# A change to a kernel

A Trainium2 kernel in Tile. Each change is traced through the code before it is run; then its result is given, and at the end why.

## The inputs

From the reference program:

~~~python
kernel_name = 'mk_recurrent_d1_jaxref_r8_b58ba0'
_drawn_inputs = setup_inputs
def setup_inputs(seed: int=0):
    np.random.seed(seed)
    _w = jnp.asarray
    def _L0_attn_setup():
        import jax, jax.numpy as jnp
        import numpy as np
        EMBED_DIM = 256
        NUM_HEADS = 32
        HEAD_DIM = EMBED_DIM // NUM_HEADS
        BATCH = 2
        SEQ_LEN = 256
        key = jax.random.key(seed)
        ks = jax.random.split(key, 5)
        scale = 1.0 / np.sqrt(EMBED_DIM)
        x = jax.random.normal(ks[0], (BATCH, SEQ_LEN, EMBED_DIM), dtype=jnp.float32)
        Wq = jax.random.normal(ks[1], (EMBED_DIM, EMBED_DIM), dtype=jnp.float32) * scale
        Wk = jax.random.normal(ks[2], (EMBED_DIM, EMBED_DIM), dtype=jnp.float32) * scale
        Wv = jax.random.normal(ks[3], (EMBED_DIM, EMBED_DIM), dtype=jnp.float32) * scale
        Wo = jax.random.normal(ks[4], (EMBED_DIM, EMBED_DIM), dtype=jnp.float32) * scale
        return {'x': x, 'Wq': Wq, 'Wk': Wk, 'Wv': Wv, 'Wo': Wo}
    _L0_attn_in = _L0_attn_setup()
    def _L0_ffn_setup():
        import jax, jax.numpy as jnp
        import numpy as np
        N_GROUP = 8
        TOPK_GROUP = 3
        TOP_K = 6
        ROUTED_SCALE = 1.0
        key = jax.random.key(seed)
        ks = jax.random.split(key, 8)
        B, S, H, I, E = (2, 256, 256, 128, 32)
        SI = 2 * I
        s = 0.02
        return {'hidden_states': jax.random.normal(ks[0], (B, S, H), jnp.float32), 'gate_weight': jax.random.normal(ks[1], (E, H), jnp.float32) * s, 'w1': jax.random.normal(ks[2], (E, I, H), jnp.float32) * s, 'w2': jax.random.normal(ks[3], (E, H, I), jnp.float32) * s, 'w3': jax.random.normal(ks[4], (E, I, H), jnp.float32) * s, 'sw1': jax.random.normal(ks[5], (SI, H), jnp.float32) * s, 'sw2': jax.random.normal(ks[6], (H, SI), jnp.float32) * s, 'sw3': jax.random.normal(ks[7], (SI, H), jnp.float32) * s}
    _L0_ffn_in = _L0_ffn_setup()
    _d = {'L0_attn_x': _L0_attn_in['x'], 'L0_attn_Wq': _L0_attn_in['Wq'], 'L0_attn_Wk': _L0_attn_in['Wk'], 'L0_attn_Wv': _L0_attn_in['Wv'], 'L0_attn_Wo': _L0_attn_in['Wo'], 'L0_ffn_gate_weight': _L0_ffn_in['gate_weight'], 'L0_ffn_w1': _L0_ffn_in['w1'], 'L0_ffn_w2': _L0_ffn_in['w2'], 'L0_ffn_w3': _L0_ffn_in['w3'], 'L0_ffn_sw1': _L0_ffn_in['sw1'], 'L0_ffn_sw2': _L0_ffn_in['sw2'], 'L0_ffn_sw3': _L0_ffn_in['sw3']}
    _x0 = _d['L0_attn_x']
    _d['L0_attn_x'] = jax.random.normal(jax.random.fold_in(jax.random.key(seed), 1), (8, 512, 256), dtype=_x0.dtype)
    del _x0
    return _d
def setup_inputs(seed=0):
    import zlib
    import numpy as np
    out = dict(_drawn_inputs(seed))
    spreads = {}
    factors = {'L0_attn_Wq': 7.196,
     'L0_attn_Wk': 7.267,
     'L0_attn_Wv': 7.167,
     'L0_attn_Wo': 7.189,
     'L0_ffn_gate_weight': 8.0,
     'L0_ffn_w1': 8.0,
     'L0_ffn_w2': 8.0,
     'L0_ffn_w3': 8.0,
     'L0_ffn_sw1': 7.606,
     'L0_ffn_sw2': 7.551,
     'L0_ffn_sw3': 7.53}
    for name, (base, spread) in spreads.items():
        noise = np.random.default_rng([zlib.crc32(name.encode()), seed]).standard_normal(out[name].shape)
        drawn = base * np.exp(spread * noise) if base else spread * noise
        out[name] = jnp.asarray(drawn.astype(out[name].dtype))
    for name, factor in factors.items():
        out[name] = (out[name] * factor).astype(out[name].dtype)
    return out
~~~

## The kernel

This version passes the check below.

~~~python
import itertools
import math
from contextlib import ExitStack
import concourse.bass as bass
import concourse.tile as tile
from concourse import mybir
from concourse._compat import with_exitstack
from concourse.bass import ds
from concourse.masks import make_identity
F32 = mybir.dt.float32
F16 = mybir.dt.float16
I32 = mybir.dt.int32
AF = mybir.ActivationFunctionType
ALU = mybir.AluOpType
AX = mybir.AxisListType
PSUM = bass.MemoryType.PSUM
MARKS = {}
PROXY = lambda e: e
def mark(i, label):
    MARKS[i.ins.name] = label
    return i
DRAM = bass.MemoryType.DRAM
P = 128
H = 256
T = 4096
NE = 32
NG = 8
K = 6
GT = 4
NGRP = T // (P * GT)
BLOCKS = [1, 1, 2, 2, 1, 1]
CAPS = [128, 128, 256, 256, 128, 128]
LOW = [48, 48, 128, 128, 48, 48]
SIZE = [128, 256, 256]
BUF = [0, 1, 2, 1, 0, 2]
LIVE = 5
NDVE = 2
PLAN = """
x0 s n0 x1 z0 r0 n1@0 x2 W4@0 z1 r1 n2@0 W8@0 A g0 x3 r2 n3 g1 z2 z3 W20 B u16 L
r3 g2 u16 x4 g3 n4 a0 r4 c0 u2 c0 u2 c0 u2 c0 u2 g4 a1 x5 n5 r5 c1 u2 c1 u2 c1 u2 c1 u2 g5 u16
a2 c2 u2 c2 u2 c2 u2 c2 u2 a3 x6 n6 r6 c3 u2 c3 u2 c3 u2 c3 u2 g6 x7 n7 r7 g7 u16
a4 c4 u2 c4 u2 c4 u2 c4 u2 a5 c5 u2 c5 u2 c5 u2 c5 u2 u99 a6 a7
"""
NGT = 8
BIG = 262144.0
NEG = -1.0e30
LOWEST = -3.0e38
MARK = 3.0e38
WS = 16.0
IWS = 1.0 / 16.0
HS = 1.0 / 256.0
GS = 0.25
SM = 16.0 / math.sqrt(8.0)
TRIPLE = ((0, 0), (0, 1), (1, 0))
@with_exitstack
def moe_attention_kernel(ctx: ExitStack, tc: tile.TileContext, x, gate, wall, sw13, sw2, aw, out):
    nc = tc.nc
    V, A, G, PE, SP = map(PROXY, (nc.vector, nc.scalar, nc.gpsimd, nc.tensor, nc.sync))
    NB = len(BLOCKS)
    first = [sum(BLOCKS[:b]) for b in range(NB)]
    const = ctx.enter_context(tc.tile_pool(name="const", bufs=1))
    dram = ctx.enter_context(tc.tile_pool(name="dram", bufs=1, space=DRAM))
    def ct(shape, dtype, name):
        return const.tile(shape, dtype, tag=name, name=name)
    ident = ct([P, P], F16, "ident")
    tri = ct([P, P], F16, "tri")
    ones = ct([P, P], F16, "ones")
    mhalf = ct([P, 2], F32, "mhalf")
    base = ct([P, NB, NE], F16, "base")
    lim = ct([P, NB, NE], F16, "lim")
    flag = ct([P, NB], F32, "flag")
    gw = ct([P, 2, 2, NE], F16, "gw")
    AW = ct([P, 2, 4, 2, H], F16, "AW")
    Wh = [ct([P, 2, 768], F16, f"W{e}") for e in range(NE)]
    SW = ct([P, 2, 1024], F16, "SW")
    SW2 = ct([P, 2, 512], F16, "SW2")
    wk = ct([P, NGRP, GT, K], F32, "wk")
    gidx = ct([P, NGRP, GT, K], I32, "gidx")
    gdat = ct([P, GT, 16], F32, "gdat")
    edat = ct([P, GT, 34], F32, "edat")
    xs = [dram.tile([NE * n, 512], F16, name=f"xs{i}") for i, n in enumerate(SIZE)]
    xs = [xs[i] for i in BUF]
    ys = [dram.tile([NE * CAPS[b], H], F32, name=f"ys{b}") for b in range(NB)]
    comb = dram.tile([NGRP, P, GT, NE], F32, name="comb")
    psA = ctx.enter_context(tc.tile_pool(name="psA", bufs=2, space=PSUM))
    psY = ctx.enter_context(tc.tile_pool(name="psY", bufs=2, space=PSUM))
    psB = ctx.enter_context(tc.tile_pool(name="psB", bufs=4, space=PSUM))
    def bg(shape, dtype, name):
        return psB.tile(shape, dtype, tag="bg", name=name)
    main = ExitStack()
    moe = main.enter_context(tc.tile_pool(name="moe", bufs=2))
    live = main.enter_context(tc.tile_pool(name="live", bufs=LIVE))
    ep = main.enter_context(tc.tile_pool(name="ep", bufs=2))
    rp = main.enter_context(tc.tile_pool(name="route", bufs=1))
    start = ExitStack()
    wp = start.enter_context(tc.tile_pool(name="start", bufs=3))
    make_identity(nc, ident)
    V.memset(ones, 1.0)
    V.memset(tri, 1.0)
    G.affine_select(out=tri, in_=tri, compare_op=ALU.is_gt, fill=0.0, base=0, pattern=[[1, P]], channel_multiplier=-1)
    V.memset(mhalf, -0.5)
    V.memset(flag, 0.0)
    V.memset(gdat, LOWEST)
    V.memset(edat, LOWEST)
    bi = rp.tile([P, NE], I32, name="bi")
    G.iota(bi, pattern=[[1, NE]], base=0, channel_multiplier=0)
    for b in range(NB):
        V.tensor_scalar(base[:, b, :], bi, CAPS[b] / P, None, ALU.mult)
        V.tensor_scalar(lim[:, b, :], bi, 1.0, float(CAPS[b]), ALU.add, ALU.mult)
    zero = Wh[NE - 1][:, 1, :512]
    V.memset(zero, 0.0)
    def split(hi, lo, src, scale):
        A.activation(hi, src, AF.Copy, scale=scale)
        V.scalar_tensor_tensor(lo, src, scale, hi, ALU.mult, ALU.subtract)
    def zero_rows(b, eng, e0=0):
        n = CAPS[b] - LOW[b]
        v = xs[b][: NE * CAPS[b], :].rearrange("(e r) f -> r e f", e=NE)
        for q in range(e0, NE, 4):
            mark(eng.dma_start(v[LOW[b] :, q : q + 4, :], zero[:n].unsqueeze(1).to_broadcast([n, 4, 512])), f"Z{b}")
    def load_small():
        g32 = wp.tile([P, 2, NE], F32, tag="wst", name="g32")
        SP.dma_start(g32, gate)
        split(gw[:, 0], gw[:, 1], g32, WS)
    XS, xnT, M = {}, {}, {}
    def raw(g):
        return xnT[g].rearrange("p a b -> p (a b)").bitcast(F32).rearrange("p (t h) -> p t h", t=GT)
    def norm(g):
        xsg = ep.tile([P, GT, 512], F16, tag="XS", name=f"XS{g}", bufs=3)
        XS[g] = xsg
        xt = raw(g)
        mv = rp.tile([P, GT, 2], F32, tag="mv", name="mv", bufs=2)
        rs = rp.tile([P, GT], F32, tag="rs", name="rs", bufs=2)
        nb = rp.tile([P, GT], F32, tag="nb", name="nb", bufs=2)
        for h in range(2) if g == 0 else [None]:
            ts = range(GT) if h is None else range(h * 2, h * 2 + 2)
            part = slice(ts[0], ts[-1] + 1)
            for t in ts:
                st = rp.tile([P, 6], F32, tag="st", name="st", bufs=2)
                mark(V.bn_stats(st, xt[:, t, :]), f"N{g}")
                V.bn_aggr(mv[:, t, :], st)
            V.tensor_scalar(rs[:, part], mv[:, part, 1], 1e-5, None, ALU.add)
            if h is None:
                inverse_root(rs)
            else:
                G.tensor_tensor(rs[:, part], rs[:, part], mhalf, ALU.pow)
            V.scalar_tensor_tensor(nb[:, part], mv[:, part, 0], -1.0, rs[:, part], ALU.mult, ALU.mult)
            for t in ts:
                A.activation(xsg[:, t, :H], xt[:, t, :], AF.Identity, bias=nb[:, t : t + 1], scale=rs[:, t : t + 1])
                xn = rp.tile([P, H], F32, tag="xn", name="xn", bufs=2)
                if g < NDVE:
                    V.tensor_scalar(xn, xt[:, t, :], rs[:, t : t + 1], nb[:, t : t + 1], ALU.mult, ALU.add)
                else:
                    A.activation(xn, xt[:, t, :], AF.Identity, bias=nb[:, t : t + 1], scale=rs[:, t : t + 1])
                V.tensor_tensor(xsg[:, t, H:], xn, xsg[:, t, :H], ALU.subtract)
    def inverse_root(v):
        y = rp.tile([P, GT], F32, tag="iy", name="iy")
        a = rp.tile([P, GT], F32, tag="ia", name="ia")
        bits = y.bitcast(I32)
        V.tensor_scalar(bits, v.bitcast(I32), 1, None, ALU.logical_shift_right)
        V.tensor_scalar(bits, bits, -1.0, float(0x5F3759DF), ALU.mult, ALU.add)
        for i in range(3):
            V.tensor_tensor(a, y, y, ALU.mult)
            V.scalar_tensor_tensor(a, a, -0.5, v, ALU.mult, ALU.mult)
            V.scalar_tensor_tensor(v if i == 2 else y, a, 1.5, y, ALU.add, ALU.mult)
    def load_x(g, n):
        xnT[g] = live.tile([P, 4, 512], F16, tag="xnT", name=f"xnT{g}")
        xt = raw(g)
        for t in range(0, GT, n):
            r = (g * GT + t) * P
            mark(SP.dma_start(xt[:, t : t + n, :], x[r : r + n * P, :].rearrange("(t p) h -> p t h", p=P)), f"X{g}")
    SEL = {}
    def route(b, g):
        gi = g - first[b]
        xsg = XS[g]
        for h in range(2):
            tp = bg([P, 4, 256], F16, f"tp{g}_{h}")
            for t in range(2):
                for c in range(4):
                    PE.transpose(tp[:, c, t * P : t * P + P], xsg[:, h * 2 + t, c * P : c * P + P], ident)
            moved = A.copy(xnT[g][:, :, h * 256 : h * 256 + 256], tp)
        lp = bg([P, GT, NE], F32, f"lp{g}")
        for t in range(GT):
            n = 0
            for c in range(2):
                for xh, wh in TRIPLE:
                    PE.matmul(lp[:, t, :], xnT[g][:, xh * 2 + c, t * P : t * P + P], gw[:, wh, c, :], start=(n == 0), stop=(n == 5))
                    n += 1
        V.tensor_reduce(gdat[:, :, :NG], lp.rearrange("p t (g i) -> p t g i", g=NG), AX.X, ALU.max)
        m8 = rp.tile([P, GT, 8], F32, tag="m8", name="m8")
        gsel = rp.tile([P, GT, 16], F32, tag="sel", name="gsel")
        nmx = ep.tile([P, GT], F32, tag="nmx", name="nmx", bufs=LIVE)
        lg = ep.tile([P, GT, NE], F32, tag="lg", name="lg", bufs=LIVE)
        A.copy(lg, lp)
        for t in range(GT):
            V.max(m8[:, t, :], gdat[:, t, :NG])
        V.tensor_scalar(nmx, m8[:, :, 0], -IWS, None, ALU.mult)
        V.memset(m8[:, :, 3:], LOWEST)
        for t in range(GT):
            V.match_replace(gsel[:, t, :], m8[:, t, :], gdat[:, t, :], MARK)
        pen = rp.tile([P, GT, NG], F32, tag="pen", name="pen")
        V.tensor_scalar(pen, gsel[:, :, :NG], 1e38, NEG, ALU.is_lt, ALU.mult)
        V.tensor_tensor(
            edat[:, :, :NE].rearrange("p t (g i) -> p t g i", g=NG),
            lp.rearrange("p t (g i) -> p t g i", g=NG),
            pen.unsqueeze(3).to_broadcast([P, GT, NG, NE // NG]),
            ALU.add,
        )
        e8 = rp.tile([P, GT, 8], F32, tag="e8", name="e8")
        esel = rp.tile([P, GT, 34], F32, tag="sel", name="esel")
        for t in range(GT):
            V.max(e8[:, t, :], edat[:, t, :NE])
        V.memset(e8[:, :, K:], LOWEST)
        for t in range(GT):
            V.match_replace(esel[:, t, :], e8[:, t, :], edat[:, t, :], MARK)
        S = ep.tile([P, GT, NE], F16, tag="S", name=f"S{g}", bufs=LIVE)
        SEL[g] = S
        V.tensor_scalar(S, esel[:, :, :NE], 1e38, None, ALU.is_gt)
        rk = bg([P, GT, NE], F32, f"rk{g}")
        done = [base[:, b, :]] + [SEL[q][:, t, :] for q in range(first[b], g) for t in range(GT)]
        for t in range(GT):
            PE.matmul(rk[:, t, :], tri, S[:, t, :], start=True, stop=False)
            for n, s in enumerate(done):
                PE.matmul(rk[:, t, :], ones, s, start=False, stop=(n == len(done) - 1))
            done.append(S[:, t, :])
        cap = CAPS[b]
        pos = ep.tile([P, GT, NE], F32, tag="pos", name="pos", bufs=LIVE)
        V.scalar_tensor_tensor(pos, rk, 1.0, S, ALU.add, ALU.mult)
        beyond = rp.tile([P, GT, NE], F32, tag="sel", name="beyond")
        V.tensor_tensor(beyond, pos, lim[:, b, :].unsqueeze(1).to_broadcast([P, GT, NE]), ALU.is_gt)
        V.scalar_tensor_tensor(pos, beyond, BIG, pos, ALU.mult, ALU.add)
        p8 = ep.tile([P, GT, 8], F32, tag="p8", name="p8", bufs=LIVE)
        for t in range(GT):
            mark(V.max(p8[:, t, :], pos[:, t, :]), f"R{g}")
        six = ep.tile([P, GT, K], I32, tag="six", name=f"six{g}")
        V.tensor_scalar(six, p8[:, :, :K], -1.0, None, ALU.add)
        ANCHOR[g] = moved.ins, V.tensor_scalar(gidx[:, g], p8[:, :, :K], -1.0, float(NE * cap - 1), ALU.add, ALU.min).ins
        scat = []
        for t in range(GT):
            for k in range(K):
                i = G.indirect_dma_start(
                    out=xs[b][:], out_offset=bass.IndirectOffsetOnAxis(ap=six[:, t, k : k + 1], axis=0),
                    in_=xsg[:, t, :], in_offset=None, bounds_check=NE * cap - 1, oob_is_err=False,
                )
                scat.append(mark(i, f'S{g}'))
        for n, i in enumerate(scat):
            for q in SCAT.setdefault(b, []) + scat[:n]:
                tc.declare_no_dep(i.ins, q.ins, reason="each scatter writes rows of its own")
        SCAT[b] += scat
        if gi == BLOCKS[b] - 1:
            cn = bg([P, NE], F32, f"cn{b}")
            todo = [(SEL[q], t) for q in range(first[b], g + 1) for t in range(GT)]
            for n, (s, t) in enumerate(todo):
                PE.matmul(cn, ones, s[:, t, :], start=(n == 0), stop=(n == len(todo) - 1))
            V.tensor_reduce(flag[:, b : b + 1], cn, AX.X, ALU.max)
            V.tensor_scalar(flag[:, b : b + 1], flag[:, b : b + 1], float(cap), None, ALU.is_gt)
        WEIGH[g] = lg, nmx, S, pos, p8
    def weigh_exp(g, after):
        lg, nmx, S, pos, p8 = WEIGH[g]
        z = rp.tile([P, GT], F32, tag="z", name="z", bufs=2)
        with tc.issue_after(after):
            for t in range(GT):
                A.activation(lg[:, t, :], lg[:, t, :], AF.Exp, bias=nmx[:, t : t + 1], scale=IWS, accum_out=z[:, t : t + 1])
        WEIGH[g] = lg, z, S, pos, p8
    def weigh(g):
        ex, z, S, pos, p8 = WEIGH.pop(g)
        zs = rp.tile([P, GT], F32, tag="zs", name="zs")
        V.tensor_tensor(ex, ex, S, ALU.mult)
        V.tensor_reduce(zs, ex, AX.X, ALU.add)
        V.scalar_tensor_tensor(z, z, 1e-20, zs, ALU.mult, ALU.add)
        V.reciprocal(z, z)
        V.tensor_tensor(ex, ex, z.unsqueeze(2).to_broadcast([P, GT, NE]), ALU.mult)
        SP.dma_start(comb[g], ex)
        for t in range(GT):
            eq = rp.tile([P, K, NE], F32, tag="eq", name="eq")
            V.tensor_tensor(
                eq, pos[:, t, :].unsqueeze(1).to_broadcast([P, K, NE]), p8[:, t, :K].unsqueeze(2).to_broadcast([P, K, NE]), ALU.is_equal
            )
            V.tensor_tensor(eq, eq, ex[:, t, :].unsqueeze(1).to_broadcast([P, K, NE]), ALU.mult)
            V.tensor_reduce(wk[:, g, t, :], eq, AX.X, ALU.add)
    SCAT, WEIGH, ANCHOR = {}, {}, {}
    XL = {}
    WL = {}
    def attention_weights():
        for i in range(4):
            t32 = wp.tile([P, 2, H], F32, tag="wst", name=f"aw{i}")
            SP.dma_start(t32, aw[:, i])
            split(AW[:, 0, i], AW[:, 1, i], t32, 1.0)
    def shared_weights():
        for i in range(2):
            t32 = wp.tile([P, 512], F32, tag="wst", name=f"sw{i}")
            SP.dma_start(t32, sw13[:, i])
            split(SW[:, 0, i * 512 : i * 512 + 512], SW[:, 1, i * 512 : i * 512 + 512], t32, WS)
        t32 = wp.tile([P, 512], F32, tag="wst", name="sw2")
        SP.dma_start(t32, sw2)
        split(SW2[:, 0], SW2[:, 1], t32, WS)
    def expert_weights(e):
        w32 = wp.tile([P, 768], F32, tag="wst", name=f"w{e}")
        WL[e] = mark(SP.dma_start(w32, wall[:, e]), f'W')
        split(Wh[e][:, 0], Wh[e][:, 1], w32, WS)
    def product(dst, lhs, rhs):
        for m in range(2):
            n = 0
            for c in range(2):
                for a, b in TRIPLE:
                    PE.matmul(dst[:, m, :], lhs(a, c, m), rhs(b, c), start=(n == 0), stop=(n == 5))
                    n += 1
    def gram(g):
        M[g] = live.tile([P, 2, 2, H], F16, tag="M", name=f"M{g}")
        xsg = XS[g]
        ps = bg([P, 2, H], F32, f"G{g}")
        for m in range(2):
            n = 0
            for t in range(GT):
                for a, b in TRIPLE:
                    PE.matmul(ps[:, m, :], xsg[:, t, a * H + m * P : a * H + m * P + P], xsg[:, t, b * H : b * H + H], start=(n == 0), stop=(n == 11))
                    n += 1
        split(M[g][:, 0], M[g][:, 1], ps, GS)
    def attention(g):
        gm = M[g]
        def hl(name):
            return ep.tile([P, 2, 2, H], F16, tag="hl", name=name, bufs=1)
        ps = bg([P, 2, H], F32, f"T{g}")
        product(ps, lambda a, c, m: gm[:, a, c, m * P : m * P + P], lambda b, c: AW[:, b, 1, c, :])
        t1 = hl("t1")
        split(t1[:, 0], t1[:, 1], ps, GS)
        ps = bg([P, 2, H], F32, f"S{g}")
        product(ps, lambda a, c, m: AW[:, a, 0, c, m * P : m * P + P], lambda b, c: t1[:, b, c, :])
        mx = rp.tile([P, 2], F32, tag="mx", name="mx")
        mark(V.tensor_reduce(mx, ps, AX.X, ALU.max), f'A{g}')
        V.tensor_scalar(mx, mx, -SM, None, ALU.mult)
        sm = rp.tile([P, 2], F32, tag="sm", name="sm")
        for m in range(2):
            last = A.activation(ps[:, m, :], ps[:, m, :], AF.Exp, bias=mx[:, m : m + 1], scale=SM, accum_out=sm[:, m : m + 1])
        weigh_exp(g, last.ins)
        V.reciprocal(sm, sm)
        am = hl("am")
        for m in range(2):
            A.activation(am[:, 0, m, :], ps[:, m, :], AF.Copy, scale=sm[:, m : m + 1])
            V.scalar_tensor_tensor(am[:, 1, m, :], ps[:, m, :], sm[:, m : m + 1], am[:, 0, m, :], ALU.mult, ALU.subtract)
        ps = bg([P, 2, H], F32, f"U{g}")
        product(ps, lambda a, c, m: am[:, a, c, m * P : m * P + P], lambda b, c: AW[:, b, 3, c, :])
        um = hl("um")
        split(um[:, 0], um[:, 1], ps, 1.0)
        ps = bg([P, 2, H], F32, f"M{g}")
        product(ps, lambda a, c, m: AW[:, a, 2, c, m * P : m * P + P], lambda b, c: um[:, b, c, :])
        split(M[g][:, 0], M[g][:, 1], ps, 1.0)
    def layer1(ps1, ps3, w, xt):
        for m, ps in ((0, ps1), (1, ps3)):
            i = 0
            for c in range(2):
                for a, b in TRIPLE:
                    PE.matmul(ps, w(a, c, m), xt(b, c), start=(i == 0), stop=(i == 5))
                    i += 1
    def gated(pool, ps1, ps3, n, hi, lo, tag, bufs):
        s = pool.tile([P, n], F32, tag=tag, name="s", bufs=bufs)
        A.activation(s, ps1, AF.Silu, scale=IWS)
        h = pool.tile([P, n], F32, tag=tag, name="h", bufs=bufs)
        V.scalar_tensor_tensor(h, ps3, HS, s, ALU.mult, ALU.mult)
        A.copy(hi, h)
        V.tensor_tensor(lo, h, hi, ALU.subtract)
    def unit(b, u):
        cap = CAPS[b]
        ws = [Wh[(u * 256 + j * P) // cap] for j in range(2)]
        rows = slice(u * 256, u * 256 + 256)
        xt = moe.tile([P, 4, 256], F16, tag="xt", name=f"xt{b}_{u}", bufs=3)
        mark(SP.dma_start_transpose(out=xt[:], in_=xs[b][rows, :]), f"T{b}")
        ps = psA.tile([P, 2, 256], F32, tag="a", name=f"a{b}_{u}")
        for o in range(0, 256, cap):
            w = ws[o // P]
            layer1(
                ps[:, 0, o : o + cap], ps[:, 1, o : o + cap],
                lambda a, c, m: w[:, a, c * 256 + m * P : c * 256 + m * P + P],
                lambda a, c: xt[:, a * 2 + c, o : o + cap],
            )
        hh = moe.tile([P, 2, 256], F16, tag="hh", name="hh")
        gated(moe, ps[:, 0, :], ps[:, 1, :], 256, hh[:, 0, :], hh[:, 1, :], "m", 4)
        py = psY.tile([P, 2, H], F32, tag="y", name=f"y{b}_{u}")
        for j in range(2):
            for n, (a, q) in enumerate(TRIPLE):
                PE.matmul(py[:, j, :], hh[:, a, j * P : j * P + P], ws[j][:, q, 512:], start=(n == 0), stop=(n == 2))
        yt = moe.tile([P, 2, H], F32, tag="yt", name="yt")
        mark(A.copy(yt, py), f"Y{b}")
        SP.dma_start(ys[b][rows, :].rearrange("(j p) h -> p j h", p=P), yt)
    def shared(pool, xt, name):
        sh = pool.tile([P, 2, 2, 512], F16, tag="sh", name=f"sh{name}", bufs=1)
        for j in range(2):
            p1 = bg([P, 512], F32, f"s1{name}_{j}")
            p3 = bg([P, 512], F32, f"s3{name}_{j}")
            layer1(p1, p3, lambda a, c, m: SW[:, a, c * 512 + m * 256 + j * P : c * 512 + m * 256 + j * P + P], lambda a, c: xt[:, a * 2 + c, :])
            gated(pool, p1, p3, 512, sh[:, j, 0, :], sh[:, j, 1, :], "g", 2)
        return sh
    def outer(ps, xt, sh, m, t):
        n = 0
        for j in range(2):
            for a, q in TRIPLE:
                PE.matmul(ps[:, 0, :], sh[:, j, a, t * P : t * P + P], SW2[:, q, j * H : j * H + H], start=(n == 0), stop=(n == 5))
                n += 1
        n = 0
        for c in range(2):
            for a, q in TRIPLE:
                PE.matmul(ps[:, 1, :], xt[:, a * 2 + c, t * P : t * P + P], m[:, q, c, :], start=(n == 0), stop=(n == 5))
                n += 1
    def combine(b, g):
        sh = shared(late, xnT[g], f"c{g}")
        for t in range(GT):
            r = (g * GT + t) * P
            xr = late.tile([P, H], F32, tag="xr", name=f"xr{g}_{t}", bufs=3)
            SP.dma_start(xr, x[r : r + P, :])
            gt = []
            for k in range(K):
                gk = late.tile([P, H], F32, tag="gt", name=f"gt{g}_{t}_{k}", bufs=NGT)
                mark(G.indirect_dma_start(
                    out=gk[:], out_offset=None, in_=ys[b][:],
                    in_offset=bass.IndirectOffsetOnAxis(ap=gidx[:, g, t, k : k + 1], axis=0),
                ), f"G{g}")
                gt.append(gk)
            ps = bg([P, 2, H], F32, f"o{g}_{t}")
            outer(ps, xnT[g], sh, M[g], t)
            acc = late.tile([P, H], F32, tag="acc", name="acc", bufs=2)
            prev = ps[:, 0, :]
            for k in range(K):
                V.scalar_tensor_tensor(acc, gt[k], wk[:, g, t, k : k + 1], prev, ALU.mult, ALU.add)
                prev = acc
            finish(acc, ps, xr)
            SP.dma_start(out[r : r + P, :], xr)
            yield
    def finish(acc, ps, xr):
        A.activation(acc, acc, AF.Silu)
        V.tensor_tensor(acc, acc, ps[:, 1, :], ALU.mult)
        V.tensor_tensor(xr, acc, xr, ALU.add)
    of = [b for b in range(NB) for _ in range(BLOCKS[b])]
    work = iter([(b, u) for b in range(NB) for u in range(NE * CAPS[b] // 256)])
    experts = iter(range(NE))
    open_ = {}
    late = None
    def emit(what, n):
        nonlocal late
        if what == "x":
            load_x(n, 1 if n == 0 else 2 if n == 1 else 4)
        elif what == "s":
            load_small()
        elif what == "n":
            norm(n)
        elif what == "z":
            zero_rows(n, SP, NE // 2 if n == 3 else 0)
        elif what == "r":
            route(of[n], n)
        elif what == "k":
            weigh(n)
        elif what == "g":
            gram(n)
        elif what == "a":
            attention(n)
            weigh(n)
        elif what == "W":
            for e in itertools.islice(experts, n):
                expert_weights(e)
        elif what == "A":
            attention_weights()
        elif what == "B":
            shared_weights()
        elif what == "L":
            start.close()
            late = main.enter_context(tc.tile_pool(name="late", bufs=2))
        elif what == "u":
            for b, u in itertools.islice(work, n):
                unit(b, u)
        elif what == "c":
            if n not in open_:
                open_[n] = combine(of[n], n)
            next(open_[n])
    for step in PLAN.split():
        step, _, behind = step.partition("@")
        with ExitStack() as st:
            if behind:
                for i in ANCHOR[int(behind)]:
                    st.enter_context(tc.issue_after(i))
            emit(step[0], int(step[1:] or 0))
    for b, u in work:
        unit(b, u)
    for g in range(NGRP):
        for _ in open_.pop(g, None) or combine(of[g], g):
            pass
    main.close()
_INS = ["x", "gate", "wall", "sw13", "sw2", "aw"]
def kernel(**inputs):
    import numpy as _np
    import concourse.bacc as _bacc
    import concourse.tile as _tile
    from concourse import mybir as _mybir
    from concourse.bass_utils import run_bass_kernel_spmd as _run
    g = {k: _np.asarray(v) for k, v in inputs.items()}
    x = _np.ascontiguousarray(g["L0_attn_x"]).reshape(T, H)
    def chunks(w):
        return w.reshape(2, P, -1).transpose(1, 0, 2)
    gate = chunks(g["L0_ffn_gate_weight"].T)
    w1 = g["L0_ffn_w1"].transpose(2, 0, 1).reshape(2, P, NE, P)
    w3 = g["L0_ffn_w3"].transpose(2, 0, 1).reshape(2, P, NE, P)
    w13 = _np.stack([w1, w3], axis=0).transpose(2, 3, 1, 0, 4).reshape(P, NE, 512)
    w2 = g["L0_ffn_w2"].transpose(2, 0, 1)
    wall = _np.concatenate([w13, w2], axis=2)
    s1, s3 = chunks(g["L0_ffn_sw1"].T), chunks(g["L0_ffn_sw3"].T)
    sw13 = _np.concatenate([s1, s3], axis=2)
    sw2 = chunks(g["L0_ffn_sw2"].T).reshape(P, 512)
    aw = _np.stack([chunks(g["L0_attn_Wq"]), chunks(g["L0_attn_Wk"]), chunks(g["L0_attn_Wv"].T), chunks(g["L0_attn_Wo"])], axis=1)
    data = dict(x=x, gate=gate, wall=wall, sw13=sw13, sw2=sw2, aw=aw)
    nc = _bacc.Bacc("TRN2", target_bir_lowering=False, num_devices=1)
    arrays, args = {}, []
    for name in _INS:
        a = _np.ascontiguousarray(data[name])
        arrays[f"in_{name}"] = a
        args.append(nc.dram_tensor(f"in_{name}", a.shape, _mybir.dt.from_np(a.dtype), kind="ExternalInput").ap())
    o = nc.dram_tensor("out_0", (T, H), F32, kind="ExternalOutput").ap()
    with _tile.TileContext(nc, schedule_with_timeline_sim=True) as tc:
        moe_attention_kernel(tc, *args, o)
    r = _run(nc, [arrays], core_ids=[0])
    return r.results[0]["out_0"].reshape(8, 512, H)
~~~

## The check

Each version is built for the chip and then run in the instruction-level simulator with its race detector on. The run must end, and the outputs must be finite and agree with the reference within bounds. A version can fail by a data race, a semaphore race, a deadlock, NaN or inf, wrong values, a read of memory that it has not written, or a refusal by the build. The simulator fills memory that was never written with NaN and refuses most reads of bytes that still belong to an earlier tile. Tile gives a tile its slot at its first write; tiles of one tag take their slots in the order in which the code first writes them, while other ready work may be reordered; a deadlock over slots is found when the kernel is built.

## Change 1, to the kernel above

~~~diff
--- before.py
+++ after.py
@@ -37,11 +37,14 @@
 NDVE = 2
 PLAN = """
 x0 s n0 x1 z0 r0 n1@0 x2 W4@0 z1 r1 n2@0 W8@0 A g0 x3 r2 n3 g1 z2 z3 W20 B u16 L
-r3 g2 u16 x4 g3 n4 a0 r4 c0 u2 c0 u2 c0 u2 c0 u2 g4 a1 x5 n5 r5 c1 u2 c1 u2 c1 u2 c1 u2 g5 u16
-a2 c2 u2 c2 u2 c2 u2 c2 u2 a3 x6 n6 r6 c3 u2 c3 u2 c3 u2 c3 u2 g6 x7 n7 r7 g7 u16
-a4 c4 u2 c4 u2 c4 u2 c4 u2 a5 c5 u2 c5 u2 c5 u2 c5 u2 u99 a6 a7
+r3 g2 u16 x4 g3 n4 a0 k0 r4 c0 u2 c0 u2 c0 u2 c0 u2 g4 a1 k1 x5 n5 r5 c1 u2 c1 u2 c1 u2 c1 u2 g5 u16
+a2 c2 u2 c2 u2 c2 u2 c2 u2 a3 k3 x6 n6 r6 c3 u2 c3 u2 c3 u2 c3 u2 g6 x7 n7 r7 g7 u16
+a4 c4 u2 c4 u2 c4 u2 c4 u2 a5 k5 c5 u2 c5 u2 c5 u2 c5 u2 u99 a6 k6 a7 k7
 """
 NGT = 8
+NSH = 1
+NPA = 2
+NPY = 1
 BIG = 262144.0
 NEG = -1.0e30
 LOWEST = -3.0e38
@@ -82,9 +85,9 @@
     xs = [xs[i] for i in BUF]
     ys = [dram.tile([NE * CAPS[b], H], F32, name=f"ys{b}") for b in range(NB)]
     comb = dram.tile([NGRP, P, GT, NE], F32, name="comb")
-    psA = ctx.enter_context(tc.tile_pool(name="psA", bufs=2, space=PSUM))
-    psY = ctx.enter_context(tc.tile_pool(name="psY", bufs=2, space=PSUM))
-    psB = ctx.enter_context(tc.tile_pool(name="psB", bufs=4, space=PSUM))
+    psA = ctx.enter_context(tc.tile_pool(name="psA", bufs=NPA, space=PSUM))
+    psY = ctx.enter_context(tc.tile_pool(name="psY", bufs=NPY, space=PSUM))
+    psB = ctx.enter_context(tc.tile_pool(name="psB", bufs=8 - NPA - NPY, space=PSUM))
     def bg(shape, dtype, name):
         return psB.tile(shape, dtype, tag="bg", name=name)
     main = ExitStack()
@@ -107,13 +110,14 @@
     for b in range(NB):
         V.tensor_scalar(base[:, b, :], bi, CAPS[b] / P, None, ALU.mult)
         V.tensor_scalar(lim[:, b, :], bi, 1.0, float(CAPS[b]), ALU.add, ALU.mult)
-    zero = Wh[NE - 1][:, 1, :512]
-    V.memset(zero, 0.0)
+    ZERO = Wh[NE - 1][:, 1, :512]
+    V.memset(ZERO, 0.0)
     def split(hi, lo, src, scale):
         A.activation(hi, src, AF.Copy, scale=scale)
         V.scalar_tensor_tensor(lo, src, scale, hi, ALU.mult, ALU.subtract)
     def zero_rows(b, eng, e0=0):
         n = CAPS[b] - LOW[b]
+        zero = ZERO
         v = xs[b][: NE * CAPS[b], :].rearrange("(e r) f -> r e f", e=NE)
         for q in range(e0, NE, 4):
             mark(eng.dma_start(v[LOW[b] :, q : q + 4, :], zero[:n].unsqueeze(1).to_broadcast([n, 4, 512])), f"Z{b}")
@@ -278,7 +282,7 @@
             V.tensor_tensor(eq, eq, ex[:, t, :].unsqueeze(1).to_broadcast([P, K, NE]), ALU.mult)
             V.tensor_reduce(wk[:, g, t, :], eq, AX.X, ALU.add)
     SCAT, WEIGH, ANCHOR = {}, {}, {}
-    XL = {}
+    SH = {}
     WL = {}
     def attention_weights():
         for i in range(4):
@@ -382,7 +386,7 @@
         mark(A.copy(yt, py), f"Y{b}")
         SP.dma_start(ys[b][rows, :].rearrange("(j p) h -> p j h", p=P), yt)
     def shared(pool, xt, name):
-        sh = pool.tile([P, 2, 2, 512], F16, tag="sh", name=f"sh{name}", bufs=1)
+        sh = pool.tile([P, 2, 2, 512], F16, tag="sh", name=f"sh{name}", bufs=NSH)
         for j in range(2):
             p1 = bg([P, 512], F32, f"s1{name}_{j}")
             p3 = bg([P, 512], F32, f"s3{name}_{j}")
@@ -401,7 +405,7 @@
                 PE.matmul(ps[:, 1, :], xt[:, a * 2 + c, t * P : t * P + P], m[:, q, c, :], start=(n == 0), stop=(n == 5))
                 n += 1
     def combine(b, g):
-        sh = shared(late, xnT[g], f"c{g}")
+        sh = SH.get(g) or shared(late, xnT[g], f"c{g}")
         for t in range(GT):
             r = (g * GT + t) * P
             xr = late.tile([P, H], F32, tag="xr", name=f"xr{g}_{t}", bufs=3)
@@ -445,13 +449,14 @@
             zero_rows(n, SP, NE // 2 if n == 3 else 0)
         elif what == "r":
             route(of[n], n)
-        elif what == "k":
-            weigh(n)
         elif what == "g":
             gram(n)
         elif what == "a":
             attention(n)
+        elif what == "k":
             weigh(n)
+        elif what == "h":
+            SH[n] = shared(late, xnT[n], f"c{n}")
         elif what == "W":
             for e in itertools.islice(experts, n):
                 expert_weights(e)
@@ -478,6 +483,9 @@
             emit(step[0], int(step[1:] or 0))
     for b, u in work:
         unit(b, u)
+    for g in list(WEIGH):
+        if len(WEIGH[g][1].shape) and g in WEIGH:
+            weigh(g)
     for g in range(NGRP):
         for _ in open_.pop(g, None) or combine(of[g], g):
             pass
~~~

### Trace

1. The diff, hunk by hunk.
   - PLAN gains `k0 k1 k3 k5 k6 k7` after the matching `a` steps; NSH=1, NPA=2, NPY=1 are new names.
   - PSUM pools: psA 2 slots, psY 2 to 1, psB 4 to 8-2-1=5.
   - `zero` becomes `ZERO`, with a local alias in `zero_rows`.
   - `XL` becomes `SH`; tag "sh" takes bufs=NSH=1.
   - `combine` takes `SH.get(g) or shared(...)`.
   - `emit`: "a" only calls `attention(n)`, "k" calls `weigh(n)`, "h" fills `SH`.
   - After the unit loop, a new loop weighs every key left in WEIGH. This touches wk, comb, and the tags "z", "zs", "eq", "lg", "nmx", "S", "pos", "p8".

2. PSUM pools. Each psA and psY tile is [P, 2, 256] F32 = 2048 bytes, one bank. The largest "bg" tiles are [P, 2, 256] or [P, 512] F32, or [P, 4, 256] F16, all 2048 bytes. The sum is 2+1+5 = 8 banks, and the Trainium skill's page "PSUM — Partial Sum Buffer" gives 8 banks per partition. It fits exactly.

3. Does one psY slot block? In `unit`, py is written by six matmuls and read by `A.copy(yt, py)`; nothing else holds it. The next py waits for that copy, which needs only a yt slot, freed by the store of an earlier yt. No cycle there.

4. The `ZERO` rename. `V.memset(ZERO, 0.0)` writes Wh[31][:, 1, :512]; `zero_rows` reads `zero = ZERO`. The readers z0..z3 stand before the last `split` into Wh[31]: W4+W8+W20 = 32 experts and z2, z3 precede W20. Same bytes, same order. Closed.

5. `SH`. No step in PLAN starts with "h", so SH stays empty, `SH.get(g)` is None and `shared` is called as before, with bufs=1 as before. Closed.

6. Which groups are weighed, and when? By hand over the PLAN:
   - Line 2: `a0 k0`, later `a1 k1`, each before c0, c1.
   - Line 3: `a2 c2 u2 c2 u2 c2 u2 c2 u2 a3 k3`. There is no k2.
   - Line 4: `a4 c4 u2 ... a5 k5 c5 ... u99 a6 k6 a7 k7`. There is no k4.
   
   So WEIGH keeps keys 2 and 4 to the end; `list(WEIGH)` is [2, 4], and weigh(2), weigh(4) are issued after k7. The condition `len(WEIGH[g][1].shape)` is 2 for z [P, GT], so both are called.

7. Does c2 read wk[:, 2] before its write? `combine(2)` issues `V.scalar_tensor_tensor(acc, gt[k], wk[:, g, t, k : k + 1], prev, ...)` for all four t in the four c2 steps. The only writer of wk is `V.tensor_reduce(wk[:, g, t, :], eq, AX.X, ALU.add)` in `weigh`, and for g=2 that comes later in the code. wk has one slot in const and no memset. The read precedes the write in program order, so the dependency recorded is write after read. Run, this would read never-written bytes, NaN. The same holds for c4. This is a fault on every schedule, but it needs the kernel to run.

8. Do the late weighs also pin slots? z is `rp.tile([P, GT], F32, tag="z", name="z", bufs=2)` in `weigh_exp`, first written by `accum_out=z[:, t : t + 1]`. Its last use is in `weigh`: `V.tensor_tensor(ex, ex, z.unsqueeze(2).to_broadcast(...), ALU.mult)`. Walk the two slots:
   - a0: z0 takes a slot; k0 frees it. a1: z1, freed by k1.
   - a2: z2 takes one, and its last reader is the trailing weigh(2).
   - a3: z3 takes the other, freed by k3.
   - a4: z4 takes the slot z3 left; its last reader is the trailing weigh(4).
   - a5: z5 needs a slot. Both are held, by z2 and z4.
   
   So the Exp of group 5 waits until weigh(2) or weigh(4) is done with z.

9. Can weigh(2) be scheduled ahead of a5, since other ready work may move? Its first op `V.tensor_tensor(ex, ex, S, ALU.mult)` can move. The next one first-writes `zs = rp.tile([P, GT], F32, tag="zs", name="zs")`, a tag in rp with bufs=1. Tiles of one tag are first written in code order: zs of groups 0, 1, 3, 5, 6, 7, then 2, then 4. So zs2 comes behind zs5.

10. What does zs5 need? `V.tensor_reduce(zs, ex, AX.X, ALU.add)` reads ex5, written by the multiply with S, which reads the four outputs of `A.activation(lg..., AF.Exp, ..., accum_out=z[...])` of group 5. That activation first-writes z5. The chain is:
    - z5 waits for the release of z2 or z4.
    - z2's release waits for `V.scalar_tensor_tensor(z, z, 1e-20, zs, ...)` with zs2, and z4's likewise with zs4.
    - zs2 and zs4 are first written only after zs5.
    - zs5 waits for the Exp that writes z5.
    
    That is a closed cycle. It does not depend on engine timing or on which of the two slots is picked. The tag "eq", one slot too, has the same order and gives a second edge.

11. Would the old code meet it? There `weigh(n)` followed each `attention(n)`, so at most one z was pending. The pinning comes only from the missing k2 and k4.

12. The five-slot tags "lg", "nmx", "S", "pos", "p8". r5 reuses what group 0 left, r6 what group 1 left. At r7 groups 2, 3, 4, 5, 6 hold five, of which 3 was weighed at k3; S3's other readers, among them the rank and count matmuls of group 3's block, are also issued by then. From a free pool r7 gets group 3's slot. These tags need not block, but that does not help z.

13. Reads of comb: `SP.dma_start(comb[g], ex)` has no reader, so its late issue has no effect on an output.

14. Weighing. Two faults stand: the slot cycle over z and zs from group 5, and the unwritten wk[:, 2] and wk[:, 4] read by c2 and c4. The second shows only when instructions execute; the first stops scheduling while the kernel is built, and it holds on every schedule. The forecast is that the build finds a deadlock over slots, with the NaN read of wk never reached.

Verdict before the run: it deadlocks (chance of passing: 2 in 100).

### Result

The version deadlocked.

~~~text
DeadlockException: Deadlock detected!
Tile eq_8023 (needed by I-8024, InstTensorTensor from kernel.py::279) is waiting for a slot of tag 'eq' (without tag= or offset=, a tile's tag is its name) of pool 'route' (bufs=1); all of that tag's slots are held by eq_8019.
Tile z_7970 (needed by I-7971, InstActivation from kernel.py::266) is waiting for a slot of tag 'z' (without tag= or offset=, a tile's tag is its name) of pool 'route' (bufs=2); all of that tag's slots are held by z_5095, z_7300.
Tile gt5_1_2_8224 (needed by I-8227, InstDMACopy from kernel.py::416) is waiting for a slot of tag 'gt' of pool 'late' (bufs=8); all of that tag's slots are held by gt5_0_0_8078, gt5_0_1_8082, gt5_0_2_8086, gt5_0_3_8090, gt5_0_4_8094, gt5_0_5_8098, gt5_1_0_8216, gt5_1_1_8220.
Tile xr5_3_8490 (needed by I-8491, InstDMACopy from kernel.py::412) is waiting for a slot of tag 'xr' of pool 'late' (bufs=3); all of that tag's slots are held by xr5_0_8076, xr5_1_8214, xr5_2_8352.
Tile o6_1_9695 (needed by I-9696, InstMatmult from kernel.py::400) is waiting for a slot of tag 'bg' of pool 'psB' (bufs=5); all of that tag's slots are held by o5_0_8102, o5_1_8240, o5_2_8378, o5_3_8516, o6_0_9645.
If the tiles on a line above must be live at the same time, raise bufs= for their tag or give some of them another tag.
  line 522, in kernel: with _tile.TileContext(nc, schedule_with_timeline_sim=True) as tc:
~~~

## Trying a fix

Steps 6 to 10 found it: `z_5095` and `z_7300` are z2 and z4, pinned without `k2` and `k4`; I-7971 is group 5's Exp. `eq_8019` waits for ex5, holding back `eq_8023`. Weighing before `c2` and `c4` also cures step 7's unwritten `wk`.

~~~diff
--- before.py
+++ after.py
@@ -39,6 +39,6 @@
 x0 s n0 x1 z0 r0 n1@0 x2 W4@0 z1 r1 n2@0 W8@0 A g0 x3 r2 n3 g1 z2 z3 W20 B u16 L
 r3 g2 u16 x4 g3 n4 a0 k0 r4 c0 u2 c0 u2 c0 u2 c0 u2 g4 a1 k1 x5 n5 r5 c1 u2 c1 u2 c1 u2 c1 u2 g5 u16
-a2 c2 u2 c2 u2 c2 u2 c2 u2 a3 k3 x6 n6 r6 c3 u2 c3 u2 c3 u2 c3 u2 g6 x7 n7 r7 g7 u16
-a4 c4 u2 c4 u2 c4 u2 c4 u2 a5 k5 c5 u2 c5 u2 c5 u2 c5 u2 u99 a6 k6 a7 k7
+a2 k2 c2 u2 c2 u2 c2 u2 c2 u2 a3 k3 x6 n6 r6 c3 u2 c3 u2 c3 u2 c3 u2 g6 x7 n7 r7 g7 u16
+a4 k4 c4 u2 c4 u2 c4 u2 c4 u2 a5 k5 c5 u2 c5 u2 c5 u2 c5 u2 u99 a6 k6 a7 k7
 """
 NGT = 8
~~~

Every `a` step is now followed at once by its `k` step, so the code order of the weighing is that of the passing kernel and at most one z is pending. `weigh` pops its key, so the trailing loop finds nothing. `wk` is written before each `combine`. What remains new is one psY slot, which the copy of the earlier py frees, and five psB slots; the total stays 8 banks. The risk left is small. Chance of passing: 95 in 100.

The patched version passed the check.

The patched version passed, which confirms that `k2` and `k4` remove the deadlock; it was not run on a chip. The patch cures the fault. It gives up the late weighing of groups 2 and 4, so the trailing loop over `WEIGH` finds nothing. The code shows another place to mend: "c" in `emit` could weigh a pending group before it opens `combine`. The pool sizes passed only together, so none is proven alone.

## Why change 1 failed

The deciding rule is the check's own: a tile takes its slot at its first write, and tiles of one tag are first written in code order. Until the change, "a" called `weigh(n)` right after `attention(n)`, so the order of `zs` followed the order of the Exps, no z stayed pending past the next group, and each `wk[:, g]` was written before its `combine`.

On a chip. The build stops while the instructions are being ordered, so no program exists and nothing reaches a chip.

The trace in hindsight. The forecast was right. Steps 6, 8, 9 and 10 decided it. Step 10's last sentence is wrong to call "eq" a second edge: z's last reader in `weigh` stands before the first eq, so no z release waits for an eq. The eq line of the message is most likely a consequence of the stall. Steps 1 and 12 wrongly count "nmx" with the tags that a pending weigh touches or holds: `weigh` does not read nmx, whose last reader is the Exp in `weigh_exp`. Neither slip changes the forecast. Step 3's view of one psY slot is borne out: the patched version keeps `NPY = 1` and passed. Step 7's second fault follows from the code but was never run in the failing version. The patched version lacks it, since `k2` precedes the first `c2` and `k4` the first `c4`.

To carry over. When a fused step is split into separately scheduled ones, list for every group that each half is issued, in what order, and before its reader; then count the tiles left pending against the tag's bufs and check the code order of first writes in one-slot tags.
